# A change to a kernel

A Trainium2 kernel in raw Bass. Each change is traced through the code before it is run; then its result is given, and at the end why.

## The inputs

The reference program's inputs, by name, type and shape:

~~~text
x: float32 [16, 512, 256]
adj: float32 [16, 512, 512]
nodemask: float32 [16, 512]
L0_gnn_W1: float32 [512, 256]
L0_gnn_b1: float32 [512]
L0_gnn_gamma: float32 [512]
L0_gnn_beta: float32 [512]
L0_gnn_W2: float32 [256, 512]
L0_gnn_b2: float32 [256]
L1_gnn_Wqk: float32 [256, 512]
L1_gnn_Wv: float32 [256, 256]
~~~

## The kernel

This version passes the check below. Parts that the changes do not touch are left out, as marked.

~~~python
from contextlib import ExitStack
import concourse.bass as bass
from concourse import mybir
P = 128
F32 = mybir.dt.float32
F32R = mybir.dt.float32r
BF16 = mybir.dt.bfloat16
ALU = mybir.AluOpType
ACT = mybir.ActivationFunctionType
AX_X = mybir.AxisListType.X
EPS = 1e-5
TINY = 1.17549435e-38
def graph_kernel(nc, x, adj, nodemask, W1, b1, gamma, beta, W2, b2, Wqk, Wv, out):
    B, N, D = x.shape
    HID = W1.shape[0]
    NB = N // P
    DB = D // P
    HB = HID // P
    BANK = 512
    assert NB == 4 and DB == 2 and HB == 4 and N == BANK and HID == BANK and Wqk.shape[1] == 2 * D
    SCALE = float(D) ** -0.5
    with ExitStack() as ctx:
        def sb(name, shape, dt=F32):
# ... lines 24 to 26 left out
        bank = [ctx.enter_context(nc.psum_tensor(f"bank{i}", [P, BANK], F32)) for i in range(8)]
# ... lines 28 to 30 left out
        adj_raw = [sb(f"adj_raw{q}", [P, NB, N]) for q in range(2)]
        adj_masked = [sb(f"adj_masked{q}", [P, NB, N]) for q in range(2)]
        x_raw = [sb(f"x_raw{q}", [P, NB, D]) for q in range(2)]
        H = [sb(f"H{q}", [P, NB, N], F32R) for q in range(2)]
        H_bf = sb("H_bf", [P, NB, N], BF16)
        HT = [sb(f"HT{q}", [P, NB, N], F32R) for q in range(2)]
        row0 = [sb(f"row0_{q}", [P, N]) for q in range(2)]
# ... lines 38 to 41 left out
        x_hi = sb("x_hi", [P, NB, D], F32R)
# ... lines 43 to 45 left out
        m1_hi, m1_lo = wide[:, 0, 0:2, :], wide[:, 0, 2:4, :]
# ... lines 47 to 49 left out
        gy_hi, gy_lo = gy[:, 0], gy[:, 1]
        z = sb("z", [P, NB, HID])
        y1 = sb("y1", [P, 2, BANK])
        y2 = sb("y2", [P, NB, D])
        x1 = sb("x1", [P, NB, D])
        x1T_hi = sb("x1T_hi", [P, DB, N], F32R)
        x1T_lo = sb("x1T_lo", [P, DB, N], F32R)
        xmT_hi = sb("xmT_hi", [P, DB, N], F32R)
        xmT_lo = sb("xmT_lo", [P, DB, N], F32R)
        v = sb("v", [P, 2, BANK])
        result = sb("result", [P, NB, D])
        unused = sb("unused", [P, NB, N])
# ... lines 62 to 73 left out
        ident, ident_bf, ones = sb("ident", [P, P]), sb("ident_bf", [P, P], BF16), sb("ones", [P, P])
        mask_col = sb("mask_col", [P, B, NB])
        b1_row, b2_row = sb("b1_row", [P, HID]), sb("b2_row", [P, D])
        gamma_col, beta_col = sb("gamma_col", [P, HB]), sb("beta_col", [P, HB])
        W1T_hi, W1T_lo = sb("W1T_hi", [P, DB, HID], F32R), sb("W1T_lo", [P, DB, HID], F32R)
        W2T_hi, W2T_lo = sb("W2T_hi", [P, HB, D], F32R), sb("W2T_lo", [P, HB, D], F32R)
        M_hi, M_lo = sb("M_hi", [P, DB, D], F32R), sb("M_lo", [P, DB, D], F32R)
        Wv_hi, Wv_lo = sb("Wv_hi", [P, DB, D], F32R), sb("Wv_lo", [P, DB, D], F32R)
        w2beta = sb("w2beta", [P, 2, D])
        W1_in = adj_masked[0][:, 0:2, :].rearrange("p a n -> p (a n)").rearrange("p (k d) -> p k d", d=D)
        W2_in = adj_masked[0][:, 2:4, :]
        Wqk_in = adj_masked[1][:, 0:2, :]
        Wv_in = adj_masked[1][:, 2, :].rearrange("p (k d) -> p k d", d=D)
        W2T_f = x1[:, :, :].rearrange("p a n -> p (a n)").rearrange("p (k d) -> p k d", d=D)
        WqkT_f = y2[:, :, :].rearrange("p a n -> p (a n)").rearrange("p (k d) -> p k d", d=D)
        beta_wide = y1[:, :, :].rearrange("p a n -> p (a n)")[:, 0:HB * P].rearrange("p (k n) -> p k n", n=P)
        adj_in = [sem(f"adj_in{q}") for q in range(2)]
        x_in = [sem(f"x_in{q}") for q in range(2)]
        row0_in = [sem(f"row0_in{q}") for q in range(2)]
        maskrow_in = [sem(f"maskrow_in{q}") for q in range(2)]
        W1_loaded, W2_loaded, Wqk_loaded = sem("W1_loaded"), sem("W2_loaded"), sem("Wqk_loaded")
        Wv_loaded, columns_loaded, rows_loaded = sem("Wv_loaded"), sem("columns_loaded"), sem("rows_loaded")
        stored = sem("stored")
        HT_filled, m1_filled, m2_filled, g_filled = sem("HT_filled"), sem("m1_filled"), sem("m2_filled"), sem("g_filled")
        y2_filled, z_filled, x1T_filled = sem("y2_filled"), sem("z_filled"), sem("x1T_filled")
        xmT_filled, v_filled, n1T_filled = sem("xmT_filled"), sem("v_filled"), sem("n1T_filled")
        S_filled, y1_filled, w_filled, p_filled = sem("S_filled"), sem("y1_filled"), sem("w_filled"), sem("p_filled")
        x_hi_ready, m1_hi_ready, m2_hi_ready, g_hi_ready = sem("x_hi_ready"), sem("m1_hi_ready"), sem("m2_hi_ready"), sem("g_hi_ready")
# ... lines 102 to 104 left out
        y1_hi_ready, result_ready = sem("y1_hi_ready"), sem("result_ready")
        H_ready, H_bf_ready, Be_ready, Dn_ready = sem("H_ready"), sem("H_bf_ready"), sem("Be_ready"), sem("Dn_ready")
        m1_lo_ready, m2_lo_ready, g_lo_ready = sem("m1_lo_ready"), sem("m2_lo_ready"), sem("g_lo_ready")
        y2_ready, z_ready, x1T_lo_ready = sem("y2_ready"), sem("z_ready"), sem("x1T_lo_ready")
# ... lines 109 to 111 left out
        x1_end_ready, n1_end_ready, result_end_ready = sem("x1_end_ready"), sem("n1_end_ready"), sem("result_end_ready")
        max_ready, degree_ready = sem("max_ready"), sem("degree_ready")
# ... lines 114 to 116 left out
        shift_ready = [sem(f"shift_ready{n}") for n in range(3)]
        x_lo_ready, y1_lo_ready, masked_ready = sem("x_lo_ready"), sem("y1_lo_ready"), sem("masked_ready")
# ... lines 119 to 122 left out
        beta_ready, W1T_filled, W2T_filled = sem("beta_ready"), sem("W1T_filled"), sem("W2T_filled")
        WqkT_filled, w2beta_filled, M_filled = sem("WqkT_filled"), sem("w2beta_filled"), sem("M_filled")
        W1T_hi_ready, W2T_hi_ready, W2T_f_ready, WqkT_f_ready = sem("W1T_hi_ready"), sem("W2T_hi_ready"), sem("W2T_f_ready"), sem("WqkT_f_ready")
        M_hi_ready, Wv_hi_ready, w2beta_ready = sem("M_hi_ready"), sem("Wv_hi_ready"), sem("w2beta_ready")
        W1T_lo_ready, W2T_lo_ready, M_lo_ready, Wv_lo_ready = sem("W1T_lo_ready"), sem("W2T_lo_ready"), sem("M_lo_ready"), sem("Wv_lo_ready")
        block = ctx.enter_context(nc.Block())
        def cols(k, n=P):
            return slice(k * n, (k + 1) * n)
        def halves(bank_ap):
            return bank_ap.rearrange("p (k d) -> p k d", d=D)
        def steps(engine, step):
            step(0, 0, 0, True, True, False)
            step(1, 1, 0, True, True, True)
            with engine.Fori(1, B // 2 - 1) as t:
                step(2 * t, 0, t, True, True, True)
                step(2 * t + 1, 1, t, True, True, True)
            step(B - 2, 0, B // 2 - 1, True, True, True)
            step(B - 1, 1, B // 2 - 1, False, True, True)
            step(B, 0, B // 2, False, False, True)
# ... lines 142 to 146 left out
        def _(sp):
            def load(b, q):
                sp.dma_start(adj_raw[q][:, :, :], adj_dram[b]).then_inc(adj_in[q], 16)
                sp.dma_start(x_raw[q][:, :, :], x_dram[b]).then_inc(x_in[q], 16)
                sp.dma_start(row0[q][:, :], adj_rows[b, 0:1, :].to_broadcast([P, N])).then_inc(row0_in[q], 16)
# ... lines 152 to 159 stand in the diff
                sp.dma_start(beta_col[:, :], beta.rearrange("(k p) -> p k", p=P)).then_inc(columns_loaded, 16)
            sp.dma_start(b1_row[:, :], b1.rearrange("(a h) -> a h", a=1).to_broadcast([P, HID])).then_inc(rows_loaded, 16)
            sp.dma_start(b2_row[:, :], b2.rearrange("(a d) -> a d", a=1).to_broadcast([P, D])).then_inc(rows_loaded, 16)
            sp.dma_start(mask_col[:, :, :], nodemask.rearrange("b (p k) -> p b k", k=NB)).then_inc(rows_loaded, 16)
            load(1, 1)
            def step(i, q, half, prepare, head, tail):
                if prepare and not (isinstance(i, int) and i + 2 >= B):
                    sp.wait_ge(H_ready, i + 1)
                    sp.wait_ge(H_bf_ready, NB * i + NB)
                    sp.wait_ge(degree_ready, NB * i + NB)
                    sp.wait_ge(masked_ready, NB * i + NB)
                    sp.wait_ge(x_hi_ready, i + 1)
                    sp.wait_ge(x_lo_ready, i + 1)
                    sp.wait_ge(base_ready, i + 1)
                    load(i + 2, q)
                if tail:
                    sp.wait_ge(result_ready, i)
                    sp.wait_ge(result_end_ready, i)
                    sp.dma_start(out_dram[i - 1], result[:, :, :]).then_inc(stored, 16)
            steps(sp, step)
            sp.wait_ge(stored, 16 * B)
        @block.tensor
        def _(pe):
            def transpose_H(h):
                for k in range(2):
                    for c in range(NB):
                        last = pe.transpose(HT_bank[h][:, cols(NB * k + c)], H_bf[:, c, cols(2 * h + k)], ident_bf[:, :])
                last.then_inc(HT_filled, 1)
            def gather_edges(q, hi, lo, banks, filled):
                for k in range(NB):
                    for c in range(NB):
                        for part in (hi, lo):
                            last = pe.matmul(bank[banks[k // 2]][:, cols(k % 2, D)], H[q][:, c, cols(k)], part[:, c, :],
# ... lines 193 to 195 left out
            def make_m1(n, q):
                pe.wait_ge(H_ready, n + 1)
                pe.wait_ge(x_hi_ready, n + 1)
                pe.wait_ge(x_lo_ready, n + 1)
                gather_edges(q, x_hi, x_lo, (0, 1), m1_filled)
            pe.wait_ge(ident_ready, 1)
            pe.wait_ge(ident_bf_ready, 1)
# ... lines 203 to 221 stand in the diff
                for d in range(DB):
                    last = pe.transpose(bank[6 + k // 2][:, (k % 2) * D + d * P:(k % 2) * D + (d + 1) * P],
# ... lines 224 to 242 stand in the diff
                nq = 1 - q
                if tail:
                    pe.wait_ge(y1_hi_ready, 2 * i)
                    pe.wait_ge(y1_lo_ready, 2 * i)
                    if not (isinstance(i, int) and i < 2):
                        pe.wait_ge(exp_ready, i - 1)
                        pe.wait_ge(p_ready, i - 1)
                    gather_edges(nq, halves_of(gy_hi), halves_of(gy_lo), (2, 3), m2_filled)
                if head:
                    pe.wait_ge(m1_lo_ready, 2 * i + 2)
# ... lines 253 to 264 stand in the diff
                        for e in range(NB):
                            for part in (m2_hi, m2_lo):
                                last = pe.matmul(bank[6 + c // 2][:, cols(c % 2, D)], HT[nq][:, e, cols(c)],
                                                 halves_of(part)[:, e, :],
# ... lines 269 to 271 left out
                if head:
                    pe.wait_ge(g_hi_ready, 2 * i + 2)
                    pe.wait_ge(g_lo_ready, 2 * i + 2)
                    if isinstance(i, int) and i == 0:
                        pe.wait_ge(W1T_lo_ready, 2)
                    for c in range(NB):
                        for d in range(DB):
                            for g, w in ((gy_hi, W1T_hi), (gy_hi, W1T_lo), (gy_lo, W1T_hi)):
                                last = pe.matmul(bank[c][:, :], g[:, d, cols(c)], w[:, d, :],
                                                 start=(d == 0 and g is gy_hi and w is W1T_hi),
                                                 stop=(d == DB - 1 and g is gy_lo))
                        last.then_inc(z_filled, 1)
                if prepare:
                    pe.wait_ge(H_bf_ready, NB * i + 2 * NB)
# ... lines 286 to 292 stand in the diff
                    pe.wait_ge(x1_end_ready, i)
                    if not head:
                        pe.wait_ge(scored, NB * i - NB)
                    for d in range(DB):
                        for c in range(NB):
                            last = pe.transpose(bank[4 + d][:, cols(c)], x1[:, c, cols(d)], ident[:, :])
                        last.then_inc(x1T_filled, 1)
                if prepare:
# ... lines 301 to 306 stand in the diff
                    for d in range(DB):
                        pe.wait_ge(x1T_hi_ready, 2 * i - 1 + d)
                        for a in range(DB):
                            for w in (M_hi, M_lo):
                                pe.matmul(bank[2 + a][:, :], w[:, d, cols(a)], x1T_hi[:, d, :],
                                          start=(d == 0 and w is M_hi), stop=False)
                    pe.wait_ge(x1T_lo_ready, 2 * i)
                    for a in range(DB):
                        for d in range(DB):
                            last = pe.matmul(bank[2 + a][:, :], M_hi[:, d, cols(a)], x1T_lo[:, d, :],
                                             start=False, stop=(d == DB - 1))
                        last.then_inc(xmT_filled, 1)
                    for c in range(NB):
                        for s, w in ((x1T_hi, Wv_hi), (x1T_hi, Wv_lo), (x1T_lo, Wv_hi)):
                            for d in range(DB):
                                last = pe.matmul(bank[4 + c // 2][:, cols(c % 2, D)], s[:, d, cols(c)], w[:, d, :],
                                                 start=(d == 0 and s is x1T_hi and w is Wv_hi),
                                                 stop=(d == DB - 1 and s is x1T_lo))
                        if c % 2:
                            last.then_inc(v_filled, 1)
                def make_S(blocks):
                    for c in blocks:
                        if c >= 2:
                            pe.wait_ge(v_ready, 2 * i - 3 + c)
                        for s, r in ((xmT_hi, x1T_hi), (xmT_hi, x1T_lo), (xmT_lo, x1T_hi)):
                            if c == 0 and s is xmT_lo:
                                pe.wait_ge(xmT_lo_ready, 2 * i)
                            for d in range(DB):
                                last = pe.matmul(bank[S_bank[c]][:, :], s[:, d, cols(c)], r[:, d, :],
                                                 start=(d == 0 and s is xmT_hi and r is x1T_hi),
                                                 stop=(d == DB - 1 and s is xmT_lo))
                        last.then_inc(S_filled, 1)
                if tail:
                    pe.wait_ge(xmT_hi_ready, 2 * i)
                    make_S((0, 1))
                if head:
                    pe.wait_ge(n1_ready, i + 1)
# ... lines 344 to 352 stand in the diff
                        last.then_inc(n1T_filled, 1)
                if tail:
                    make_S((2, 3))
                def make_y1(c, blocks=range(HB)):
                    for k in blocks:
                        if c == 0:
                            pe.wait_ge(n1T_hi_ready, HB * i + k + 1)
                            pe.wait_ge(n1T_lo_ready, HB * i + k + 1)
                        for s, w in ((n1T_hi, W2T_hi), (n1T_hi, W2T_lo), (n1T_lo, W2T_hi)):
                            last = pe.matmul(bank[6 + c // 2][:, cols(c % 2, D)], s[:, k, cols(c)], w[:, k, :],
                                             start=(k == 0 and s is n1T_hi and w is W2T_hi),
                                             stop=(k == HB - 1 and s is n1T_lo))
                    if c % 2 and HB - 1 in blocks:
                        last.then_inc(y1_filled, 1)
                if head:
                    make_y1(0)
                if tail:
                    pe.wait_ge(w_ready, i)
                    for c in range(NB):
                        last = pe.transpose(bank[2][0:1, cols(c)], w_masked[:, c:c + 1], ident[:, :])
                    last.then_inc(w_filled, 1)
                if head:
                    make_y1(1)
                    make_y1(2)
                    make_y1(3, range(HB - 1))
                if tail:
                    pe.wait_ge(p_row_ready, i)
                if head:
                    make_y1(3, range(HB - 1, HB))
                if tail:
# ... lines 383 to 389 stand in the diff
            steps(pe, step)
        @block.scalar
        def _(act):
            def copy_HT(q, b, h):
                act.wait_ge(HT_filled, 2 * b + h + 1)
                for k in range(2):
                    act.activation(HT[q][:, 2 * h + k, :], HT_bank[h][:, cols(k, N)], ACT.Copy,
                                   accum_out=count[q][:, 2 * h + k:2 * h + k + 1]).then_inc(HT_ready, 1)
            def rounded(to, frm, filled, filled_at, ready):
                act.wait_ge(filled, filled_at)
                act.activation(to, frm, ACT.Copy).then_inc(ready, 1)
            def edges_hi(m_hi, q, filled, first_bank, b2, ready):
                for h in range(2):
                    act.wait_ge(filled, b2 + h + 1)
                    for k in range(2):
                        last = act.activation(m_hi[:, h, cols(k, D)], bank[first_bank + h][:, cols(k, D)], ACT.Identity,
                                              scale=Be[q][:, 2 * h + k:2 * h + k + 1], bias=0.0)
                    last.then_inc(ready, 1)
            def normalise(n, to, frm, blocks):
                for k in blocks:
# ... lines 410 to 444 stand in the diff
                if prepare:
# ... lines 446 to 451 stand in the diff
                if head:
                    relu(0)
                if tail:
                    act.wait_ge(shift_ready[1], i)
                    normalise(1, x1, y2, (0, 1)).then_inc(x1_ready, 1)
                if head:
                    relu(1)
                if tail:
                    for d in range(DB):
                        rounded(x1T_hi[:, d, :], bank[4 + d][:, :], x1T_filled, 2 * i - 1 + d, x1T_hi_ready)
# ... lines 462 to 467 stand in the diff
                    set_up_products()
                if tail:
                    for d in range(DB):
                        rounded(xmT_hi[:, d, :], bank[2 + d][:, :], xmT_filled, 2 * i - 1 + d, xmT_hi_ready)
                if prepare:
                    copy_HT(nq, i + 1, 1)
                if tail:
                    rounded(v[:, 0, :], bank[4][:, :], v_filled, 2 * i - 1, v_ready)
                if head:
                    act.wait_ge(shift_ready[0], i + 1)
                    normalise(0, z, z, (0, 1)).then_inc(n1_ready, 1)
                if tail:
                    rounded(v[:, 1, :], bank[5][:, :], v_filled, 2 * i, v_ready)
# ... lines 481 to 489 stand in the diff
                if tail:
                    act.wait_ge(bias_ready, i)
                    act.activation(exps[0:1, :], bank[2][0:1, :], ACT.Exp, scale=SCALE, bias=w_bias[0:1, 0:1],
                                   accum_out=exp_sum[0:1, 0:1]).then_inc(exp_ready, 1)
                if head:
                    y1_hi(0)
                    y1_hi(1)
# ... lines 497 to 507 stand in the diff
            def lo_of(to, frm, hi, hi_ready, hi_at, ready):
                dve.wait_ge(hi_ready, hi_at)
                dve.tensor_tensor(to, frm, hi.bitcast(F32), ALU.subtract).then_inc(ready, 1)
            def edges_lo(m_lo, m_hi, q, first_bank, h, at, hi_ready, ready):
                dve.wait_ge(hi_ready, at)
                for k in range(2):
                    last = dve.scalar_tensor_tensor(m_lo[:, h, cols(k, D)], bank[first_bank + h][:, cols(k, D)],
                                                    Be[q][:, 2 * h + k:2 * h + k + 1],
                                                    m_hi[:, h, cols(k, D)].bitcast(F32), ALU.mult, ALU.subtract)
                last.then_inc(ready, 1)
            def make_H_bf(q, blocks):
                for c in blocks:
                    dve.tensor_scalar(H_bf[:, c, :], adj_raw[q][:, c, :], 0.0, None, ALU.not_equal).then_inc(H_bf_ready, 1)
            def normalise_end(n, to, frm):
                for k in (2, 3):
                    last = dve.tensor_scalar(to[:, k, :], frm[:, k, :], rstd[n][:, k:k + 1], shift[n][:, k:k + 1],
                                             ALU.mult, ALU.add)
                return last
            def guarded_inverse(to, frm, floor, scratch, frm_ready, frm_at, mid_ready, mid_at, ready):
# ... lines 527 to 529 left out
                dve.reciprocal(to, scratch).then_inc(mid_ready, 1)
                dve.wait_ge(mid_ready, mid_at + 2)
                dve.scalar_tensor_tensor(to, frm, 0.0, to, ALU.is_gt, ALU.mult).then_inc(ready, 1)
            def make_Be(b, q):
                guarded_inverse(Be[q][:, :], count[q][:, :], 0.5, inv_count[:, :], HT_ready, NB * b + NB,
# ... lines 535 to 541 stand in the diff
                                degree_inv_ready, 2 * b, Dn_ready)
            def take_stats(n, frm, k):
                dve.bn_stats(stats[n][:, k, :], frm[:, k, :]).then_inc(stats_ready[n], 1)
            def await_stats(n, b):
# ... lines 546 to 550 left out
            def take_shift(n, b):
                dve.wait_ge(rstd_ready[n], b + 1)
                dve.scalar_tensor_tensor(shift[n][:, :], moments[n][:, :, 0], -1.0, rstd[n][:, :],
                                         ALU.mult, ALU.mult).then_inc(shift_ready[n], 1)
            dve.memset(ones[:, :], 1.0).then_inc(ones_ready, 1)
            dve.wait_ge(adj_in[0], 16)
# ... lines 557 to 596 stand in the diff
                    dve.wait_ge(base_ready, i)
                    if not (isinstance(i, int) and i < 2):
                        dve.wait_ge(result_ready, i - 1)
                    for h in range(2):
                        dve.wait_ge(y2_filled, 2 * i - 1 + h)
                        for c in range(2 * h, 2 * h + 2):
                            last = dve.scalar_tensor_tensor(y2[:, c, :], bank[6 + h][:, cols(c % 2, D)],
                                                            Dn[nq][:, c:c + 1], base[:, c, :], ALU.mult, ALU.add)
                        last.then_inc(y2_ready, 1)
                        dve.wait_ge(y2_ready, 2 * i - 1 + h)
                        for c in range(2 * h, 2 * h + 2):
                            take_stats(1, y2, c)
                    await_stats(1, i - 1)
                if prepare:
                    make_H_bf(nq, (3,))
                if tail:
                    take_moments(1)
                def make_z(c):
                    dve.wait_ge(z_filled, NB * i + c + 1)
                    dve.scalar_tensor_tensor(z[:, c, :], bank[c][:, :], Dn[q][:, c:c + 1], b1_row[:, :],
                                             ALU.mult, ALU.add).then_inc(z_ready, 1)
# ... lines 618 to 620 left out
                if head:
                    dve.wait_ge(Dn_ready, i + 1)
                    make_z(0)
                if head:
                    make_z(1)
                if tail:
                    take_shift(1, i - 1)
                    dve.wait_ge(shift_ready[1], i)
                    normalise_end(1, x1, y2).then_inc(x1_end_ready, 1)
                if head:
# ... lines 631 to 634 left out
                if tail:
                    lo_of(x1T_lo[:, 0, :], bank[4][:, :], x1T_hi[:, 0, :], x1T_hi_ready, 2 * i - 1, x1T_lo_ready)
                    lo_of(x1T_lo[:, 1, :], bank[5][:, :], x1T_hi[:, 1, :], x1T_hi_ready, 2 * i, x1T_lo_ready)
                if head:
# ... lines 639 to 647 stand in the diff
                    take_moments(0)
                if tail:
                    lo_of(xmT_lo[:, 1, :], bank[3][:, :], xmT_hi[:, 1, :], xmT_hi_ready, 2 * i, xmT_lo_ready)
                if head:
# ... lines 652 to 662 stand in the diff
                                             scale=1.0, scalar=0.0, op0=ALU.mult, op1=ALU.add,
                                             accum_out=w_sum[:, c:c + 1]).then_inc(scored, 1)
# ... lines 665 to 679 stand in the diff
                                      ALU.add).then_inc(y1_ready, 1)
                if tail:
                    dve.wait_ge(w_filled, i)
                    dve.tensor_reduce(w_max[:, :], bank[2][0:1, :], AX_X, ALU.max).then_inc(max_ready, 1)
                    dve.wait_ge(max_ready, i)
                    dve.tensor_scalar(w_bias[:, :], w_max[:, :], -SCALE, None, ALU.mult).then_inc(bias_ready, 1)
                if head:
                    make_y1(0)
                if tail:
                    dve.wait_ge(exp_ready, i)
                    dve.reciprocal(exp_inv[:, :], exp_sum[:, :]).then_inc(exp_inv_ready, 1)
                    dve.wait_ge(exp_inv_ready, i)
                    dve.tensor_scalar(p_row[:, :], exps[:, :], exp_inv[:, :], None, ALU.mult).then_inc(p_row_ready, 1)
# ... lines 693 to 698 stand in the diff
                    dve.wait_ge(p_filled, i)
# ... lines 700 to 705 stand in the diff
                    for c in range(NB):
                        dve.wait_ge(y3_ready, NB * i - NB + c + 1)
                        take_stats(2, y2, c)
                    await_stats(2, i - 1)
                if prepare:
                    edges_lo(m1_lo, m1_hi, nq, 0, 0, 2 * i + 3, m1_hi_ready, m1_lo_ready)
                if tail:
# ... lines 713 to 724 stand in the diff
            def x_low(b, q):
                pool.wait_ge(x_hi_ready, b + 1)
                pool.tensor_tensor(x_lo[:, :, :], x_raw[q][:, :, :], x_hi[:, :, :].bitcast(F32),
                                   ALU.subtract).then_inc(x_lo_ready, 1)
# ... lines 729 to 736 left out
            pool.memset(ident[:, :], 0.0).then_inc(ident_zero, 1)
            pool.wait_ge(ident_zero, 1)
            pool.affine_select(out=ident[:, :], in_=ident[:, :], compare_op=ALU.not_equal, fill=1.0, base=0,
# ... lines 740 to 743 left out
            pool.wait_ge(W1T_filled, DB)
            pool.wait_ge(W2T_filled, 2)
            pool.wait_ge(WqkT_filled, 2)
            pool.wait_ge(Wv_lo_ready, 1)
            def step(i, q, half, prepare, head, tail):
                nq = 1 - q
                if head:
                    pool.wait_ge(maskrow_in[q], 16 * half + 16)
                    pool.wait_ge(adj_in[q], 16 * half + 16)
                    if not (isinstance(i, int) and i < 2):
                        pool.wait_ge(scored, NB * i - NB)
                    for c in range(NB):
                        pool.tensor_tensor(adj_masked[q][:, c, :].rearrange("p (k n) -> p k n", k=NB),
                                           adj_raw[q][:, c, :].rearrange("p (n k) -> p k n", k=NB),
                                           maskrow[q][:, :].rearrange("p (n k) -> p k n", k=NB),
                                           ALU.mult).then_inc(masked_ready, 1)
                if prepare:
                    x_low(i + 1, nq)
                if tail:
                    inverse_std(1, i - 1)
                if head:
                    if tail:
                        pool.wait_ge(y2_ready, 2 * i)
                    pool.tensor_tensor(base[:, :, :], x_raw[q][:, :, :], x_raw[q][:, :, :], ALU.add)\
# ... lines 768 to 770 left out
                                       b2_row[:, :].rearrange("p (a d) -> p a d", a=1).to_broadcast([P, NB, D]),
                                       ALU.add).then_inc(base_ready, 1)
                    inverse_std(0, i)
                def y1_low(h):
# ... lines 775 to 781 stand in the diff
                    inverse_std(2, i - 1)
            steps(pool, step)
_INS = ['x', 'adj', 'nodemask', 'L0_gnn_W1', 'L0_gnn_b1', 'L0_gnn_gamma', 'L0_gnn_beta', 'L0_gnn_W2', 'L0_gnn_b2',
        'L1_gnn_Wqk', 'L1_gnn_Wv']
# ... lines 786 to 796 left out
    shape = inputs['x'].shape
# ... lines 798 to 801 left out
~~~

## The check

Each version is built for the chip and then run in the instruction-level simulator with its race detector on. The run must end, and the outputs must be finite and agree with the reference within bounds. A version can fail by a data race, a semaphore race, a deadlock, NaN or inf, wrong values, a read of memory that it has not written, or a refusal by the build. The simulator fills memory that was never written with NaN and refuses most reads of bytes that still belong to an earlier tile. The race detector takes semaphore waits and drains, with what follows from them, as order. Queue order serves between TensorE's matmuls and transposes, except in the row-tile case below; on another engine it does not order a compute instruction's write after an earlier compute instruction's read, whatever the distance. It also counts as data races, when nothing orders them, two engines on one PSUM bank and 32-partition quadrant, reads included; two matmuls from different row tiles of one tiling mode into one bank and quadrant; and two Pool instructions in which different Q7 cores both read or both write the same 16 partitions, the cores being counted from each operand's start partition. A wait on an engine's compute instruction covers its earlier compute instructions. Most reads of SBUF or PSUM bytes last written under another tensor's name are refused, padding included.

## Change 1, to the kernel above

~~~diff
--- before.py
+++ after.py
@@ -152,8 +152,8 @@
                 sp.dma_start(maskrow[q][:, :], mask_rows[b].to_broadcast([P, N])).then_inc(maskrow_in[q], 16)
             load(0, 0)
             sp.dma_start(W1_in, W1.rearrange("(k p) d -> p k d", p=P)).then_inc(W1_loaded, 16)
+            sp.dma_start(Wqk_in, Wqk.rearrange("(k p) a -> p k a", p=P)).then_inc(Wqk_loaded, 16)
             sp.dma_start(W2_in, W2.rearrange("(k p) h -> p k h", p=P)).then_inc(W2_loaded, 16)
-            sp.dma_start(Wqk_in, Wqk.rearrange("(k p) a -> p k a", p=P)).then_inc(Wqk_loaded, 16)
             sp.dma_start(Wv_in, Wv.rearrange("(k p) d -> p k d", p=P)).then_inc(Wv_loaded, 16)
             with nc.allow_non_contiguous_dma(reason="two columns of 512 numbers, once"):
                 sp.dma_start(gamma_col[:, :], gamma.rearrange("(k p) -> p k", p=P)).then_inc(columns_loaded, 16)
@@ -203,19 +203,12 @@
             pe.wait_ge(H_bf_ready, NB)
             transpose_H(0)
             transpose_H(1)
+            make_m1(0, 0)
             pe.wait_ge(W1_loaded, 16)
             for d in range(DB):
                 for k in range(HB):
                     last = pe.transpose(bank[2 + d][:, cols(k)], W1_in[:, k, cols(d)], ident[:, :])
                 last.then_inc(W1T_filled, 1)
-            pe.wait_ge(W2_loaded, 16)
-            for k in range(HB):
-                for d in range(DB):
-                    last = pe.transpose(bank[4 + k // 2][:, (k % 2) * D + d * P:(k % 2) * D + (d + 1) * P],
-                                        W2_in[:, d, cols(k)], ident[:, :])
-                if k % 2:
-                    last.then_inc(W2T_filled, 1)
-            make_m1(0, 0)
             pe.wait_ge(HT_ready, NB)
             pe.wait_ge(Wqk_loaded, 16)
             for k in range(4):
@@ -224,19 +217,25 @@
                                         Wqk_in[:, d, cols(k)], ident[:, :])
                 if k % 2:
                     last.then_inc(WqkT_filled, 1)
-            pe.wait_ge(W2T_lo_ready, 2)
+            def transpose_W2():
+                pe.wait_ge(WqkT_f_ready, 2)
+                pe.wait_ge(W2_loaded, 16)
+                for k in range(HB):
+                    for d in range(DB):
+                        last = pe.transpose(bank[6 + k // 2][:, (k % 2) * D + d * P:(k % 2) * D + (d + 1) * P],
+                                            W2_in[:, d, cols(k)], ident[:, :])
+                    if k % 2:
+                        last.then_inc(W2T_filled, 1)
             def set_up_products():
-                pe.wait_ge(WqkT_f_ready, 2)
-                pe.wait_ge(z_ready, NB)
                 for d in range(DB):
                     for a in range(2):
-                        last = pe.matmul(bank[3][:, cols(d, D)], WqkT_f[:, a, cols(d)], WqkT_f[:, 2 + a, :],
+                        last = pe.matmul(bank[4][:, cols(d, D)], WqkT_f[:, a, cols(d)], WqkT_f[:, 2 + a, :],
                                          start=(a == 0), stop=(a == 1))
                 last.then_inc(M_filled, 1)
                 pe.wait_ge(W2T_f_ready, 2)
                 pe.wait_ge(beta_ready, 1)
                 for k in range(HB):
-                    last = pe.matmul(bank[2][:, 0:D], beta_wide[:, k, :], W2T_f[:, k, :],
+                    last = pe.matmul(bank[5][:, 0:D], beta_wide[:, k, :], W2T_f[:, k, :],
                                      start=(k == 0), stop=(k == HB - 1))
                 last.then_inc(w2beta_filled, 1)
             def step(i, q, half, prepare, head, tail):
@@ -253,12 +252,17 @@
                     pe.wait_ge(HT_ready, NB * i + NB)
                     if tail and not (isinstance(i, int) and i < 2):
                         pe.wait_ge(scored, NB * i - NB)
+                    if isinstance(i, int) and i == 1:
+                        pe.wait_ge(M_lo_ready, 1)
+                        pe.wait_ge(w2beta_ready, 1)
                     for d in range(DB):
                         for e in range(NB):
                             for part in (m1_hi, m1_lo):
                                 last = pe.matmul(bank[4 + d][:, :], halves_of(part)[:, e, cols(d)], HT[q][:, e, :],
                                                  start=(e == 0 and part is m1_hi), stop=(e == NB - 1 and part is m1_lo))
                         last.then_inc(g_filled, 1)
+                if isinstance(i, int) and i == 0:
+                    transpose_W2()
                 if tail:
                     pe.wait_ge(m2_lo_ready, 2 * i)
                     for c in range(NB):
@@ -286,7 +290,7 @@
                     if tail:
                         pe.wait_ge(y2_ready, 2 * i)
                     else:
-                        pe.wait_ge(WqkT_f_ready, 2)
+                        pe.wait_ge(W2T_lo_ready, 2)
                     transpose_H(0)
                 if tail:
                     pe.wait_ge(x1_ready, i)
@@ -301,6 +305,8 @@
                     transpose_H(1)
                 if isinstance(i, int) and i == 0:
                     set_up_products()
+                    pe.wait_ge(z_ready, NB)
+                    make_m1(1, 1)
                 if tail:
                     if head:
                         pe.wait_ge(z_ready, NB * i + NB)
@@ -344,9 +350,6 @@
                     pe.wait_ge(n1_end_ready, i + 1)
                     if prepare:
                         pe.wait_ge(HT_ready, NB * i + 2 * NB)
-                    if isinstance(i, int) and i == 0:
-                        pe.wait_ge(M_lo_ready, 1)
-                        pe.wait_ge(w2beta_ready, 1)
                     for k, to in enumerate(n1T_bank):
                         for c in range(NB):
                             last = pe.transpose(bank[to][:, cols(c)], z[:, c, cols(k)], ident[:, :])
@@ -383,7 +386,7 @@
                     for c in range(NB):
                         last = pe.transpose(bank[3][:, c:c + 1], p_row[0:1, cols(c)], ident[0:1, 0:1])
                     last.then_inc(p_filled, 1)
-                if prepare:
+                if prepare and tail:
                     make_m1(i + 1, nq)
             def halves_of(part):
                 return part.rearrange("p a (k d) -> p (a k) d", d=D)
@@ -410,35 +413,37 @@
                     last = act.activation(to[:, k, :], frm[:, k, :], ACT.Identity,
                                           scale=rstd[n][:, k:k + 1], bias=shift[n][:, k:k + 1])
                 return last
+            act.wait_ge(x_in[0], 16)
+            act.activation(x_hi[:, :, :], x_raw[0][:, :, :], ACT.Copy).then_inc(x_hi_ready, 1)
             copy_HT(0, 0, 0)
             copy_HT(0, 0, 1)
-            act.activation(H[0][:, :, :], H_bf[:, :, :], ACT.Copy).then_inc(H_ready, 1)
-            act.wait_ge(x_in[0], 16)
-            act.activation(x_hi[:, :, :], x_raw[0][:, :, :], ACT.Copy).then_inc(x_hi_ready, 1)
+            act.wait_ge(Be_ready, 1)
+            edges_hi(m1_hi, 0, m1_filled, 0, 0, m1_hi_ready)
             for d in range(DB):
                 rounded(W1T_hi[:, d, :], bank[2 + d][:, :], W1T_filled, d + 1, W1T_hi_ready)
-            act.wait_ge(columns_loaded, 32)
-            for h in range(2):
-                act.wait_ge(W2T_filled, h + 1)
-                for k in range(2 * h, 2 * h + 2):
-                    last = act.activation(W2T_hi[:, k, :], bank[4 + h][:, cols(k % 2, D)], ACT.Identity,
-                                          scale=gamma_col[:, k:k + 1], bias=0.0)
-                act.activation(W2T_f[:, 2 * h:2 * h + 2, :], halves(bank[4 + h][:, :]), ACT.Copy).then_inc(W2T_f_ready, 1)
             for h in range(2):
                 rounded(WqkT_f[:, 2 * h:2 * h + 2, :], halves(bank[6 + h][:, :]), WqkT_filled, h + 1, WqkT_f_ready)
-            act.wait_ge(Be_ready, 1)
-            edges_hi(m1_hi, 0, m1_filled, 0, 0, m1_hi_ready)
             act.wait_ge(Wv_loaded, 16)
             act.activation(Wv_hi[:, :, :], Wv_in, ACT.Copy).then_inc(Wv_hi_ready, 1)
+            def split_W2():
+                act.wait_ge(columns_loaded, 32)
+                for h in range(2):
+                    act.wait_ge(W2T_filled, h + 1)
+                    for k in range(2 * h, 2 * h + 2):
+                        act.activation(W2T_hi[:, k, :], bank[6 + h][:, cols(k % 2, D)], ACT.Identity,
+                                       scale=gamma_col[:, k:k + 1], bias=0.0)
+                    act.activation(W2T_f[:, 2 * h:2 * h + 2, :], halves(bank[6 + h][:, :]), ACT.Copy).then_inc(W2T_f_ready, 1)
             def set_up_products():
-                rounded(M_hi[:, :, :], halves(bank[3][:, :]), M_filled, 1, M_hi_ready)
+                rounded(M_hi[:, :, :], halves(bank[4][:, :]), M_filled, 1, M_hi_ready)
                 act.wait_ge(w2beta_filled, 1)
-                act.activation(w2beta[:, 0, :], bank[2][:, 0:D], ACT.Copy)
-                act.activation(w2beta[:, 1, :], bank[2][:, 0:D], ACT.Copy).then_inc(w2beta_ready, 1)
+                act.activation(w2beta[:, 0, :], bank[5][:, 0:D], ACT.Copy)
+                act.activation(w2beta[:, 1, :], bank[5][:, 0:D], ACT.Copy).then_inc(w2beta_ready, 1)
             def step(i, q, half, prepare, head, tail):
                 nq = 1 - q
                 if tail:
                     edges_hi(m2_hi, nq, m2_filled, 2, 2 * i - 2, m2_hi_ready)
+                if isinstance(i, int) and i == B:
+                    finish(i - 1)
                 if head:
                     for d in range(DB):
                         rounded(gy_hi[:, d, :], bank[4 + d][:, :], g_filled, 2 * i + d + 1, g_hi_ready)
@@ -446,6 +451,11 @@
                     act.wait_ge(m1_filled, 2 * i + 2)
                     act.wait_ge(x_in[nq], 16 * (half + q) + 16)
                     act.activation(x_hi[:, :, :], x_raw[nq][:, :, :], ACT.Copy).then_inc(x_hi_ready, 1)
+                if isinstance(i, int) and i == 0:
+                    split_W2()
+                def copy_H():
+                    act.wait_ge(H_bf_ready, NB * i + 2 * NB)
+                    act.activation(H[nq][:, :, :], H_bf[:, :, :], ACT.Copy).then_inc(H_ready, 1)
                 def relu(c):
                     act.wait_ge(z_ready, NB * i + c + 1)
                     act.activation(z[:, c, :], z[:, c, :], ACT.Relu).then_inc(relu_ready, 1)
@@ -462,6 +472,8 @@
                 if head:
                     relu(2)
                     relu(3)
+                if prepare and not tail:
+                    copy_H()
                 if prepare:
                     copy_HT(nq, i + 1, 0)
                 if isinstance(i, int) and i == 0:
@@ -481,9 +493,8 @@
                 if head:
                     for k, frm in enumerate(n1T_bank):
                         rounded(n1T_hi[:, k, :], bank[frm][:, :], n1T_filled, HB * i + k + 1, n1T_hi_ready)
-                if prepare:
-                    act.wait_ge(H_bf_ready, NB * i + 2 * NB)
-                    act.activation(H[nq][:, :, :], H_bf[:, :, :], ACT.Copy).then_inc(H_ready, 1)
+                if prepare and tail:
+                    copy_H()
                 def y1_hi(h):
                     act.wait_ge(y1_ready, 2 * i + h + 1)
                     act.activation(gy_hi[:, h, :], y1[:, h, :], ACT.Copy).then_inc(y1_hi_ready, 1)
@@ -497,11 +508,13 @@
                 if prepare:
                     act.wait_ge(Be_ready, i + 2)
                     edges_hi(m1_hi, nq, m1_filled, 0, 2 * i + 2, m1_hi_ready)
-                if tail:
-                    act.wait_ge(shift_ready[2], i)
-                    if not (isinstance(i, int) and i < 2):
-                        act.wait_ge(stored, 16 * i - 16)
-                    normalise(2, result, y2, (0, 1)).then_inc(result_ready, 1)
+                if tail and not (isinstance(i, int) and i == B - 1):
+                    finish(i)
+            def finish(i):
+                act.wait_ge(shift_ready[2], i)
+                if not (isinstance(i, int) and i < 2):
+                    act.wait_ge(stored, 16 * i - 16)
+                normalise(2, result, y2, (0, 1)).then_inc(result_ready, 1)
             steps(act, step)
         @block.vector
         def _(dve):
@@ -535,7 +548,7 @@
                                 count_inv_ready, 2 * b, Be_ready)
             def sum_degree(q, blocks):
                 for c in blocks:
-                    dve.scalar_tensor_tensor(unused[:, c, :], adj_raw[q][:, c, :], 0.0, row0[q][:, :], ALU.not_equal,
+                    dve.scalar_tensor_tensor(unused[:, (c + 2) % NB, :], adj_raw[q][:, c, :], 0.0, row0[q][:, :], ALU.not_equal,
                                              ALU.mult, accum_out=degree[:, c:c + 1]).then_inc(degree_ready, 1)
             def make_Dn(b, q):
                 guarded_inverse(Dn[q][:, :], degree[:, :], TINY, inv_degree[:, :], degree_ready, NB * b + NB,
@@ -557,40 +570,49 @@
             make_H_bf(0, range(NB))
             dve.wait_ge(ident_ready, 1)
             dve.tensor_copy(ident_bf[:, :], ident[:, :]).then_inc(ident_bf_ready, 1)
+            for c in range(NB):
+                last = dve.tensor_scalar(H[0][:, c, :], adj_raw[0][:, c, :], 0.0, None, ALU.not_equal)
+            last.then_inc(H_ready, 1)
             dve.wait_ge(row0_in[0], 16)
-            sum_degree(0, range(NB))
+            sum_degree(0, range(2))
+            make_Be(0, 0)
+            sum_degree(0, range(2, NB))
             make_Dn(0, 0)
+            dve.wait_ge(Be_ready, 1)
+            for h in range(2):
+                edges_lo(m1_lo, m1_hi, 0, 0, h, h + 1, m1_hi_ready, m1_lo_ready)
+            for d in range(DB):
+                lo_of(W1T_lo[:, d, :], bank[2 + d][:, :], W1T_hi[:, d, :], W1T_hi_ready, d + 1, W1T_lo_ready)
             dve.wait_ge(columns_loaded, 32)
             dve.wait_ge(ones_ready, 1)
             for k in range(HB):
                 last = dve.tensor_scalar(beta_wide[:, k, :], ones[:, :], beta_col[:, k:k + 1], None, ALU.mult)
             last.then_inc(beta_ready, 1)
-            for d in range(DB):
-                lo_of(W1T_lo[:, d, :], bank[2 + d][:, :], W1T_hi[:, d, :], W1T_hi_ready, d + 1, W1T_lo_ready)
-            make_Be(0, 0)
-            for h in range(2):
-                dve.wait_ge(W2T_f_ready, h + 1)
-                for k in range(2 * h, 2 * h + 2):
-                    last = dve.scalar_tensor_tensor(W2T_lo[:, k, :], bank[4 + h][:, cols(k % 2, D)],
-                                                    gamma_col[:, k:k + 1], W2T_hi[:, k, :].bitcast(F32),
-                                                    ALU.mult, ALU.subtract)
-                last.then_inc(W2T_lo_ready, 1)
-            dve.wait_ge(Be_ready, 1)
-            for h in range(2):
-                edges_lo(m1_lo, m1_hi, 0, 0, h, h + 1, m1_hi_ready, m1_lo_ready)
             lo_of(Wv_lo[:, :, :], Wv_in, Wv_hi[:, :, :], Wv_hi_ready, 1, Wv_lo_ready)
             dve.wait_ge(rows_loaded, 48)
+            def split_W2():
+                for h in range(2):
+                    dve.wait_ge(W2T_f_ready, h + 1)
+                    for k in range(2 * h, 2 * h + 2):
+                        last = dve.scalar_tensor_tensor(W2T_lo[:, k, :], bank[6 + h][:, cols(k % 2, D)],
+                                                        gamma_col[:, k:k + 1], W2T_hi[:, k, :].bitcast(F32),
+                                                        ALU.mult, ALU.subtract)
+                    last.then_inc(W2T_lo_ready, 1)
             def step(i, q, half, prepare, head, tail):
                 nq = 1 - q
                 if tail:
                     edges_lo(m2_lo, m2_hi, nq, 2, 0, 2 * i - 1, m2_hi_ready, m2_lo_ready)
                     edges_lo(m2_lo, m2_hi, nq, 2, 1, 2 * i, m2_hi_ready, m2_lo_ready)
+                if isinstance(i, int) and i == B:
+                    finish(i - 1)
                 if prepare:
                     dve.wait_ge(adj_in[nq], 16 * (half + q) + 16)
                     make_H_bf(nq, (0, 1))
                 if head:
                     for d in range(DB):
                         lo_of(gy_lo[:, d, :], bank[4 + d][:, :], gy_hi[:, d, :], g_hi_ready, 2 * i + d + 1, g_lo_ready)
+                if isinstance(i, int) and i == 0:
+                    split_W2()
                 if prepare:
                     make_H_bf(nq, (2,))
                 if tail:
@@ -639,9 +661,6 @@
                     relu_stats(2)
                     relu_stats(3)
                     await_stats(0, i)
-                if isinstance(i, int) and i == 0:
-                    lo_of(M_lo[:, :, :], halves(bank[3][:, :]), M_hi[:, :, :], M_hi_ready, 1, M_lo_ready)
-                    dve.wait_ge(w2beta_ready, 1)
                 if tail:
                     lo_of(xmT_lo[:, 0, :], bank[2][:, :], xmT_hi[:, 0, :], xmT_hi_ready, 2 * i - 1, xmT_lo_ready)
                 if head:
@@ -652,11 +671,12 @@
                     take_shift(0, i)
                     dve.wait_ge(shift_ready[0], i + 1)
                     normalise_end(0, z, z).then_inc(n1_end_ready, 1)
+                if isinstance(i, int) and i == 0:
+                    lo_of(M_lo[:, :, :], halves(bank[4][:, :]), M_hi[:, :, :], M_hi_ready, 1, M_lo_ready)
+                    dve.wait_ge(w2beta_ready, 1)
                 if prepare:
                     dve.wait_ge(row0_in[nq], 16 * (half + q) + 16)
-                    sum_degree(nq, range(NB))
-                    make_Dn(i + 1, nq)
-                    make_Be(i + 1, nq)
+                    sum_degree(nq, (0,))
                 def score(c):
                     dve.wait_ge(S_filled, NB * i - NB + c + 1)
                     dve.tensor_tensor_reduce(out=unused[:, c, :], in0=bank[S_bank[c]][:, :], in1=adj_masked[nq][:, c, :],
@@ -665,15 +685,22 @@
                 if tail:
                     dve.wait_ge(masked_ready, NB * i)
                     score(0)
+                if prepare:
+                    sum_degree(nq, (1,))
+                if tail:
                     score(1)
                 if head:
                     for k, frm in enumerate(n1T_bank):
                         lo_of(n1T_lo[:, k, :], bank[frm][:, :], n1T_hi[:, k, :], n1T_hi_ready, HB * i + k + 1, n1T_lo_ready)
                 if tail:
+                    if prepare:
+                        dve.wait_ge(degree_ready, NB * i + NB + 2)
                     score(2)
                     score(3)
                     dve.wait_ge(scored, NB * i)
                     dve.tensor_tensor(w_masked[:, :], w_sum[:, :], mask_col[:, i - 1, :], ALU.mult).then_inc(w_ready, 1)
+                if prepare:
+                    make_Be(i + 1, nq)
                 def make_y1(h):
                     dve.wait_ge(y1_filled, 2 * i + h + 1)
                     dve.tensor_tensor(y1[:, h, :], bank[6 + h][:, :], w2beta[:, :, :].rearrange("p a d -> p (a d)"),
@@ -693,6 +720,8 @@
                 def make_y3(c):
                     dve.scalar_tensor_tensor(y2[:, c, :], v[:, c // 2, cols(c % 2, D)], p_col[:, c:c + 1],
                                              x1[:, c, :], ALU.mult, ALU.add).then_inc(y3_ready, 1)
+                if prepare:
+                    sum_degree(nq, (2, 3))
                 if head:
                     make_y1(1)
                 if tail:
@@ -700,6 +729,10 @@
                     dve.tensor_copy(p_col[:, :], bank[3][:, 0:NB]).then_inc(p_ready, 1)
                     dve.wait_ge(p_ready, i)
                     make_y3(0)
+                if isinstance(i, int) and i == B - 1:
+                    for h in range(2):
+                        lo_of(gy_lo[:, h, :], y1[:, h, :], gy_hi[:, h, :], y1_hi_ready, 2 * i + h + 1, y1_lo_ready)
+                if tail:
                     make_y3(1)
                     make_y3(2)
                     make_y3(3)
@@ -713,12 +746,15 @@
                     take_moments(2)
                 if prepare:
                     edges_lo(m1_lo, m1_hi, nq, 0, 1, 2 * i + 4, m1_hi_ready, m1_lo_ready)
-                if tail:
-                    take_shift(2, i - 1)
-                    dve.wait_ge(shift_ready[2], i)
-                    if not (isinstance(i, int) and i < 2):
-                        dve.wait_ge(stored, 16 * i - 16)
-                    normalise_end(2, result, y2).then_inc(result_end_ready, 1)
+                    make_Dn(i + 1, nq)
+                if tail and not (isinstance(i, int) and i == B - 1):
+                    finish(i)
+            def finish(i):
+                take_shift(2, i - 1)
+                dve.wait_ge(shift_ready[2], i)
+                if not (isinstance(i, int) and i < 2):
+                    dve.wait_ge(stored, 16 * i - 16)
+                normalise_end(2, result, y2).then_inc(result_end_ready, 1)
             steps(dve, step)
         @block.gpsimd
         def _(pool):
@@ -775,7 +811,7 @@
                     pool.wait_ge(y1_hi_ready, 2 * i + h + 1)
                     pool.tensor_tensor(gy_lo[:, h, :], y1[:, h, :], gy_hi[:, h, :].bitcast(F32),
                                        ALU.subtract).then_inc(y1_lo_ready, 1)
-                if head:
+                if head and not (isinstance(i, int) and i == B - 1):
                     y1_low(0)
                     y1_low(1)
                 if tail:
~~~

### Trace

1. Hunks in order.
- SP: the Wqk load moves ahead of the W2 load.
- PE prologue: `make_m1(0, 0)` (banks 0, 1) moves before the W1 transposes (banks 2, 3). The W2 transposes become `transpose_W2()` in banks 6, 7, run in step 0 after g. The M product moves from bank 3 to 4, w2beta from bank 2 to 5.
- PE steps: the `M_lo_ready`/`w2beta_ready` waits move from before n1T in step 0 to before g in step 1. `transpose_H(0)` in step 0 waits for `W2T_lo_ready`. `make_m1(1, 1)` moves up, before n1T.
- ACT: x_hi comes first, H[0] leaves ACT, `split_W2` moves into step 0, `copy_H` is earlier in step 0, and `finish(B-1)` is deferred into step B.
- DVE: it makes H[0]; `unused` is indexed `(c + 2) % NB`; sum_degree is spread out; make_Be and make_Dn are later; split_W2, M_lo and finish move; gy_lo is made for i = B-1.
- Pool: y1_low is skipped at i = B-1.

2. SP swap. Each load has its own semaphore, and W1_in, W2_in, Wqk_in and Wv_in are disjoint. Nothing depends on the order.

3. Does the prologue deadlock? DVE: H_bf, ident_bf, H[0] (H_ready 1), two sums, then make_Be waits for HT_ready 4. That needs ACT `copy_HT`, which needs HT_filled from PE, which needs only ident, ident_bf and H_bf. ACT waits first for x_in[0], a DMA. PE m1 needs H_ready 1, x_hi 1 and x_lo 1; Pool's first x_low call lies in left-out lines, and its result is needed before WqkT in the old code too. ACT edges_hi then has Be_ready 1 and m1_filled, DVE edges_lo follows, then W1T, Wqk and Wv. No cycle.

4. Pool waits for `W2T_filled, 2` before its steps, and that increment now sits in PE step 0. PE reaches it after m1_lo_ready 2, HT_ready 4, WqkT_f_ready 2 and W2_loaded, none of which needs a Pool step. Pool is released, and the W2_in bytes in adj_masked[0] are read before Pool overwrites them.

5. Banks 6, 7 in step 0. WqkT is read only by ACT, and `pe.wait_ge(WqkT_f_ready, 2)` precedes the W2 transposes. ACT reads bank 6+h after W2T_filled h+1; DVE reads it after W2T_f_ready h+1, ACT's last read of that bank. PE then waits W2T_lo_ready 2 before `transpose_H(0)`. HT_bank's definition is unseen, but its printed guards (y2_ready, and HT_ready before Wqk) fit banks 6 and 7. In PE's make_y1, W2T_hi and W2T_lo are covered by that same wait.

6. Banks 4, 5 for M and w2beta. g(0) is read by ACT and DVE; the z matmuls waited for g_hi_ready 2 and g_lo_ready 2. M in bank 4 is two groups one after the other, so the second start clears bits only after the first group is complete. ACT reads 4, then 5; DVE reads 4 after M_hi_ready. The next writer is g in step 1, behind `pe.wait_ge(M_lo_ready, 1)` and `w2beta_ready`. Is n1T in step 0 left exposed? n1T_bank is not printed. S for c = 0 starts before the xmT_lo wait, so it lies outside 2, 3. S(2, 3) waits for v_ready, which fits 4, 5; n1T stands before those waits. The HT_ready guard on n1T points to 6 and 7, leaving 2 and 3 for the rest. Those last held z, whose z_ready 4 is waited.

7. Aliases: WqkT_f in y2, W2T_f in x1, beta_wide in y1. The first y1 write is in DVE step 0 make_y1, after `dve.wait_ge(w2beta_ready, 1)`, which still stands before it. y2 and x1 are written in step 1, later.

8. `make_m1(1, 1)` in step 0 writes banks 0, 1 after z_ready 4. It needs H_ready 2 (ACT copy_H after relu(3), with H_bf_ready 8), x_hi 2 and x_lo 2. ACT makes x_hi after m1_filled 2; Pool's x_low follows its masking. None waits for n1T, so there is no cycle. No other step 0 write uses banks 0, 1 before the m1 edges at its end. `if prepare and tail` stops a second run.

9. H_ready now comes from two engines. ACT's first increment follows H_bf_ready 8, whose DVE instructions stand after H[0]; so a wait for 1 is met only by DVE's. H[0] reads adj_raw[0], and SP load(2, 0) waits for H_ready 1. H_bf rewritten in step 0: the PE readers are covered by make_Be's HT_ready 4; for later steps HT_ready and m1_hi_ready cover transposes and copy_H.

10. `unused` on DVE, write after write. sum 0, 1, 2, 3 write blocks 2, 3, 0, 1. Step i: sum(0)→2, score(0)→0, sum(1)→3, score(1)→1. Then `dve.wait_ge(degree_ready, NB * i + NB + 2)` covers sums 0 and 1 before score(2)→2 and score(3)→3. `scored, NB*i` is then waited before sum(2)→0 and sum(3)→1. make_Dn waits for all four sums at the end of the step, before the next score(0). Step 0 starts after the prologue's make_Dn. At B-1 there are no sums, and the blocks are covered by step B-2's waits.

11. degree: sum(0) in step i overwrites what make_Dn(i) read; `dve.wait_ge(Dn_ready, i + 1)` stands earlier in the step. Dn[nq] is rewritten after the y2 reads, with y2_ready waited. Be[nq] of b = i-1 was read by m2 edges; m2_hi_ready covers ACT, and y2_filled, behind PE's m2_lo_ready wait, covers DVE. The HT_ready target 4(i+2) is met by ACT before its m1 edges, which wait for Be_ready i+2. No cycle.

12. gy_lo at i = B-1: DVE waits y1_hi_ready 2B-1 and 2B. ACT's y1_hi needs y1_ready (make_y1(1) done) and bias_ready/exp, all earlier on DVE. The z matmuls' reads of gy_lo ended before z_filled. y1_lo_ready gets DVE's two increments only after PE's wait for 2(B-1) led to m2, y2 and onward; the final wait for 2B needs every one. Pool skips the same i, so the total stays 2B.

13. finish(B-1) in step B. ACT reads y2 blocks 0, 1; DVE waits result_ready B-1 before writing y2. DVE's own normalise_end reads y2 blocks 2, 3 and now stands after the m2_lo edges, so y2_filled no longer covers it. Does anything order it before the write of y2 block 2? For h = 0 only blocks 0, 1 are written; then `dve.wait_ge(y2_ready, 2 * i - 1 + h)` at 2B-1 waits for a DVE instruction later than normalise_end, and covers it. Blocks 2, 3 follow. shift[2] and rstd[2] are rewritten only after that point, with result_ready B-1 waited. SP at step B-1 waits for result_ready B-1, which finish gives without needing that SP step; stored 16(B-2) comes from earlier stores. PE's m2 gather in step B does not need finish.

14. Operands: tensor_scalar from SBUF F32 to SBUF F32R holding 0 or 1; lo_of over SBUF operands. The lo_of form has printed neighbours with F32R outputs. Names such as finish are defined before `steps` runs.

15. No fault stands. The riskiest access is y2 blocks 2, 3 in step B after the moved normalise_end, closed by the y2_ready 2B-1 wait. Next is `unused`, closed by the added degree_ready wait. The residual risk is in the unseen bank tables. The forecast is that the version passes.

Verdict before the run: it passes the check (chance of passing: 87 in 100).

### Result

The version passed the check.

## Why change 1 passed

A near version failed with a data race:

~~~text
RaceCondition: Single-core race (core 0)
WRITE(unused) without proper synchronization with prior op WRITE(unused) which is DVE instruction #122, but this WRITE is only synchronized with DVE instructions through #119.
[cut]
~~~

From that version to this one:

~~~diff
--- before.py
+++ after.py
@@ -549,5 +549,5 @@
             def sum_degree(q, blocks):
                 for c in blocks:
-                    dve.scalar_tensor_tensor(unused[:, c, :], adj_raw[q][:, c, :], 0.0, row0[q][:, :], ALU.not_equal,
+                    dve.scalar_tensor_tensor(unused[:, (c + 2) % NB, :], adj_raw[q][:, c, :], 0.0, row0[q][:, :], ALU.not_equal,
                                              ALU.mult, accum_out=degree[:, c:c + 1]).then_inc(degree_ready, 1)
             def make_Dn(b, q):
@@ -694,4 +694,6 @@
                         lo_of(n1T_lo[:, k, :], bank[frm][:, :], n1T_hi[:, k, :], n1T_hi_ready, HB * i + k + 1, n1T_lo_ready)
                 if tail:
+                    if prepare:
+                        dve.wait_ge(degree_ready, NB * i + NB + 2)
                     score(2)
                     score(3)
~~~

The risk lies in `unused`, a dump buffer that both the degree sums and the scores write on the Vector engine. The change places `sum_degree(nq, (0,))` and `sum_degree(nq, (1,))` among the scores. The check's rule is that semaphore waits and drains order such writes; queue order serves between TensorE's matmuls and transposes, except in the row-tile case, and the message above shows that it did not order two writes on the Vector engine.

With `unused[:, (c + 2) % NB, :]`, sums 0 and 1 write blocks 2 and 3, while `score(0)` and `score(1)` write blocks 0 and 1. `dve.wait_ge(degree_ready, NB * i + NB + 2)` then covers both sums before `score(2)` and `score(3)` reuse 2 and 3. `dve.wait_ge(scored, NB * i)` stands before sums 2 and 3 reuse 0 and 1, and `make_Dn` passes `degree_ready` with `NB * b + NB` before the next step.

The near version wrote `unused[:, c, :]` and lacked the added wait, so sum 0 and `score(0)` both wrote block 0, and sum 1 and `score(1)` block 1, with no wait on the sum before the score that follows it. The message reports two unordered writes of `unused`, the earlier being DVE #122, synchronised only through #119. The pair is likely a sum and the score of its block; the message does not name the later one. Rotation without the wait was not run.

On a chip. No chip run of this version is shown, and a pass in the simulator leaves that open.

The trace in hindsight. The forecast was right, and step 10 decided it: its block numbers and waits recount correctly. The wait inside `guarded_inverse` is left out, so its claim about `make_Dn` rests on printed arguments.

Step 1 says "make_Be and make_Dn are later"; in the prologue `make_Be(0, 0)` moves earlier, from after all four sums and `W1T_lo` to after two sums. Step 8 says "No other step 0 write uses banks 0, 1 before the m1 edges". That can hold only for writes after `make_m1(1, 1)`: the z matmuls write `bank[c]` for c = 0 to 3 earlier in step 0, and the `z_ready` wait of 4 that the step names orders them.

Steps 5 and 6 inferred `HT_bank`, `S_bank` and `n1T_bank` from guards, and step 3 leaned on an unseen `x_low` call. The pass settles these doubts for the check.

To carry over. When Vector instructions that share a dump buffer are interleaved, list the block each writes in the new order and find, between every two writes of one block, a semaphore wait that covers the earlier write or an explicit drain, even if nothing reads it.
